# Reordering within a unit: low-half splits one unit later on the vector engine, and qkv ahead of values on the tensor engine

A Trainium2 kernel in raw Bass, reviewed for correctness before it was run.

## The reference

~~~python
import numpy as np
import jax
import jax.numpy as jnp
def _softmax(x, axis=-1):
    return jax.nn.softmax(x, axis=axis)
def _gelu(x):
    return jax.nn.gelu(x, approximate=True)
def _silu(x):
    return jax.nn.silu(x)
def _sigmoid(x):
    return jax.nn.sigmoid(x)
def _layernorm(x, axis=-1, eps=1e-05):
    m = jnp.mean(x, axis=axis, keepdims=True)
    v = jnp.var(x, axis=axis, keepdims=True)
    return (x - m) / jnp.sqrt(v + eps)
def _scatter_add(tgt, idx, src, axis=0):
    return tgt.at[idx].add(src)
def _segment_sum(src, seg, n):
    return jax.ops.segment_sum(src, seg, n)
kernel_name = 'mk_conv_preact_d2_conv_nhwc256_r2_d50e73'
def setup_inputs(seed: int=0):
    np.random.seed(seed)
    _w = jnp.asarray
    def _rec_inputs():
        import jax
        import jax.numpy as jnp
        _gk = jax.random.key(seed)
        x = -8.268e-05 + 0.9999 * jax.random.normal(jax.random.fold_in(_gk, 1), (32, 56, 56, 128), jnp.float32)
        return x
    x = _rec_inputs()
    def _L0_conv_setup():
        import jax, jax.numpy as jnp
        import numpy as np
        WIN = (7, 7)
        SHIFT = (3, 3)
        HEADS = 8
        def _rel_pos_index(wh, ww):
            ch, cw = np.meshgrid(np.arange(wh), np.arange(ww), indexing='ij')
            coords = np.stack([ch, cw]).reshape(2, -1)
            rel = (coords[:, :, None] - coords[:, None, :]).transpose(1, 2, 0)
            rel[:, :, 0] += wh - 1
            rel[:, :, 1] += ww - 1
            rel[:, :, 0] *= 2 * ww - 1
            return rel.sum(-1)
        def _attn_mask(pad_H, pad_W, ws, ss):
            m = np.zeros((pad_H, pad_W))
            h_slices = ((0, -ws[0]), (-ws[0], -ss[0]), (-ss[0], None))
            w_slices = ((0, -ws[1]), (-ws[1], -ss[1]), (-ss[1], None))
            cnt = 0
            for h in h_slices:
                for w in w_slices:
                    m[h[0]:h[1], w[0]:w[1]] = cnt
                    cnt += 1
            m = m.reshape(pad_H // ws[0], ws[0], pad_W // ws[1], ws[1])
            m = m.transpose(0, 2, 1, 3).reshape(-1, ws[0] * ws[1])
            diff = m[:, None, :] - m[:, :, None]
            return np.where(diff != 0, -100.0, 0.0).astype(np.float32)
        key = jax.random.key(seed)
        ks = jax.random.split(key, 6)
        B, H, W, C = (32, 56, 56, 128)
        return {'x': jax.random.normal(ks[0], (B, H, W, C), jnp.float32), 'qkv_weight': jax.random.normal(ks[1], (3 * C, C), jnp.float32) * 0.02, 'qkv_bias': jax.random.normal(ks[2], (3 * C,), jnp.float32) * 0.02, 'proj_weight': jax.random.normal(ks[3], (C, C), jnp.float32) * 0.02, 'proj_bias': jax.random.normal(ks[4], (C,), jnp.float32) * 0.02, 'rel_pos_table': jax.random.normal(ks[5], ((2 * WIN[0] - 1) * (2 * WIN[1] - 1), HEADS), jnp.float32) * 0.02}
    _L0_conv_all = _L0_conv_setup()
    _L0_conv_in = {k: v for k, v in _L0_conv_all.items() if k in ('qkv_weight', 'qkv_bias', 'proj_weight', 'proj_bias', 'rel_pos_table')}
    del _L0_conv_all
    def _L1_conv_setup():
        import jax, jax.numpy as jnp
        import numpy as np
        K_SIZE = 3
        CH_IN = 128
        NFILT = 128
        def _magnitude_aware_weight(w):
            scale = jax.lax.stop_gradient(jnp.mean(jnp.abs(w), axis=(0, 1, 2), keepdims=True))
            bw_no_grad = scale * jnp.sign(w)
            clipped = jnp.clip(w, -1.0, 1.0)
            return jax.lax.stop_gradient(bw_no_grad) - jax.lax.stop_gradient(clipped) + clipped
        key = jax.random.key(seed)
        k1, k2 = jax.random.split(key)
        x = jax.random.normal(k1, (32, 56, 56, CH_IN), dtype=jnp.float32)
        stdv = 1.0 / np.sqrt(K_SIZE * K_SIZE * CH_IN)
        w = jax.random.normal(k2, (K_SIZE, K_SIZE, CH_IN, NFILT), dtype=jnp.float32) * stdv
        pruning_mask = jnp.ones((K_SIZE * K_SIZE * CH_IN, NFILT), dtype=jnp.float32)
        return {'x': x, 'w': w, 'pruning_mask': pruning_mask}
    _L1_conv_all = _L1_conv_setup()
    _L1_conv_in = {k: v for k, v in _L1_conv_all.items() if k in ('w', 'pruning_mask')}
    del _L1_conv_all
    return {'x': x, 'L0_conv_qkv_weight': _L0_conv_in['qkv_weight'], 'L0_conv_qkv_bias': _L0_conv_in['qkv_bias'], 'L0_conv_proj_weight': _L0_conv_in['proj_weight'], 'L0_conv_proj_bias': _L0_conv_in['proj_bias'], 'L0_conv_rel_pos_table': _L0_conv_in['rel_pos_table'], 'L1_conv_w': _L1_conv_in['w'], 'L1_conv_pruning_mask': _L1_conv_in['pruning_mask']}
def reference(x, L0_conv_qkv_weight, L0_conv_qkv_bias, L0_conv_proj_weight, L0_conv_proj_bias, L0_conv_rel_pos_table, L1_conv_w, L1_conv_pruning_mask):
    import jax
    import jax.numpy as jnp
    def _L0_conv_ref(x, qkv_weight, qkv_bias, proj_weight, proj_bias, rel_pos_table):
        import jax, jax.numpy as jnp
        import numpy as np
        WIN = (7, 7)
        SHIFT = (3, 3)
        HEADS = 8
        def _rel_pos_index(wh, ww):
            ch, cw = np.meshgrid(np.arange(wh), np.arange(ww), indexing='ij')
            coords = np.stack([ch, cw]).reshape(2, -1)
            rel = (coords[:, :, None] - coords[:, None, :]).transpose(1, 2, 0)
            rel[:, :, 0] += wh - 1
            rel[:, :, 1] += ww - 1
            rel[:, :, 0] *= 2 * ww - 1
            return rel.sum(-1)
        def _attn_mask(pad_H, pad_W, ws, ss):
            m = np.zeros((pad_H, pad_W))
            h_slices = ((0, -ws[0]), (-ws[0], -ss[0]), (-ss[0], None))
            w_slices = ((0, -ws[1]), (-ws[1], -ss[1]), (-ss[1], None))
            cnt = 0
            for h in h_slices:
                for w in w_slices:
                    m[h[0]:h[1], w[0]:w[1]] = cnt
                    cnt += 1
            m = m.reshape(pad_H // ws[0], ws[0], pad_W // ws[1], ws[1])
            m = m.transpose(0, 2, 1, 3).reshape(-1, ws[0] * ws[1])
            diff = m[:, None, :] - m[:, :, None]
            return np.where(diff != 0, -100.0, 0.0).astype(np.float32)
        B, H, W, C = x.shape
        ws, ss = (list(WIN), list(SHIFT))
        for i in range(2):
            if (H, W)[i] <= ws[i]:
                ws[i] = (H, W)[i]
                ss[i] = 0
        hd = C // HEADS
        pad_b = (ws[0] - H % ws[0]) % ws[0]
        pad_r = (ws[1] - W % ws[1]) % ws[1]
        x = jnp.pad(x, ((0, 0), (0, pad_b), (0, pad_r), (0, 0)))
        pad_H, pad_W = (H + pad_b, W + pad_r)
        shifted = ss[0] + ss[1] > 0
        if shifted:
            x = jnp.roll(x, (-ss[0], -ss[1]), axis=(1, 2))
        nWh, nWw = (pad_H // ws[0], pad_W // ws[1])
        nW, N = (nWh * nWw, ws[0] * ws[1])
        x = x.reshape(B, nWh, ws[0], nWw, ws[1], C).transpose(0, 1, 3, 2, 4, 5).reshape(B * nW, N, C)
        qkv = x @ qkv_weight.T + qkv_bias
        qkv = qkv.reshape(B * nW, N, 3, HEADS, hd).transpose(2, 0, 3, 1, 4)
        q, k, v = (qkv[0], qkv[1], qkv[2])
        q = q * hd ** (-0.5)
        attn = jnp.einsum('whnd,whmd->whnm', q, k)
        rpb = rel_pos_table[np.asarray(_rel_pos_index(ws[0], ws[1]))]
        attn = attn + jnp.transpose(rpb, (2, 0, 1))[None]
        if shifted:
            mask = jnp.asarray(_attn_mask(pad_H, pad_W, ws, ss))
            attn = attn.reshape(B, nW, HEADS, N, N) + mask[None, :, None]
            attn = attn.reshape(B * nW, HEADS, N, N)
        attn = jax.nn.softmax(attn, axis=-1)
        x = jnp.einsum('whnm,whmd->whnd', attn, v).transpose(0, 2, 1, 3).reshape(B * nW, N, C)
        x = x @ proj_weight.T + proj_bias
        x = x.reshape(B, nWh, nWw, ws[0], ws[1], C).transpose(0, 1, 3, 2, 4, 5).reshape(B, pad_H, pad_W, C)
        if shifted:
            x = jnp.roll(x, (ss[0], ss[1]), axis=(1, 2))
        return x[:, :H, :W, :]
    def _L1_conv_ref(x, w, pruning_mask):
        import jax, jax.numpy as jnp
        import numpy as np
        K_SIZE = 3
        CH_IN = 128
        NFILT = 128
        def _magnitude_aware_weight(w):
            scale = jax.lax.stop_gradient(jnp.mean(jnp.abs(w), axis=(0, 1, 2), keepdims=True))
            bw_no_grad = scale * jnp.sign(w)
            clipped = jnp.clip(w, -1.0, 1.0)
            return jax.lax.stop_gradient(bw_no_grad) - jax.lax.stop_gradient(clipped) + clipped
        kernel = _magnitude_aware_weight(w) * pruning_mask.reshape(K_SIZE, K_SIZE, CH_IN, NFILT)
        out = jax.lax.conv_general_dilated(x, kernel, window_strides=(1, 1), padding='SAME', dimension_numbers=('NHWC', 'HWIO', 'NHWC'))
        return out
    def _gn(v, G=32, eps=1e-05):
        B_, H_, W_, C_ = v.shape
        g = v.reshape(B_, H_, W_, G, C_ // G)
        m = jnp.mean(g, axis=(1, 2, 4), keepdims=True)
        s = jnp.var(g, axis=(1, 2, 4), keepdims=True)
        return ((g - m) / jnp.sqrt(s + eps)).reshape(v.shape)
    def _ln_c(v, eps=1e-06):
        m = jnp.mean(v, axis=-1, keepdims=True)
        s = jnp.var(v, axis=-1, keepdims=True)
        return (v - m) / jnp.sqrt(s + eps)
    def _ln_t(v, eps=1e-05):
        m = jnp.mean(v, axis=-1, keepdims=True)
        s = jnp.var(v, axis=-1, keepdims=True)
        return (v - m) / jnp.sqrt(s + eps)
    def _to_tokens(v):
        B_, H_, W_, C_ = v.shape
        return v.reshape(B_, H_ * W_, C_)
    def _from_tokens(t, like):
        return t.reshape(like.shape)
    x = x + _L0_conv_ref(_gn(x), L0_conv_qkv_weight, L0_conv_qkv_bias, L0_conv_proj_weight, L0_conv_proj_bias, L0_conv_rel_pos_table)
    x = x + _L1_conv_ref(_gn(x), L1_conv_w, L1_conv_pruning_mask)
    return x
_drawn_inputs = setup_inputs
def setup_inputs(seed=0):
    import zlib
    import numpy as np
    out = dict(_drawn_inputs(seed))
    spreads = {}
    factors = {'L0_conv_qkv_weight': 6.827,
     'L0_conv_qkv_bias': 8.0,
     'L0_conv_proj_weight': 6.132,
     'L0_conv_proj_bias': 3.231,
     'L0_conv_rel_pos_table': 8.0}
    for name, (base, spread) in spreads.items():
        noise = np.random.default_rng([zlib.crc32(name.encode()), seed]).standard_normal(out[name].shape)
        drawn = base * np.exp(spread * noise) if base else spread * noise
        out[name] = jnp.asarray(drawn.astype(out[name].dtype))
    for name, factor in factors.items():
        out[name] = (out[name] * factor).astype(out[name].dtype)
    return out
~~~

## The kernel before

This version passed the check below.

Parts that the change does not touch are left out, as marked.

~~~python
from contextlib import ExitStack
import concourse.bass as bass
from concourse import mybir
ALU = mybir.AluOpType
ACT = mybir.ActivationFunctionType
AX = mybir.AxisListType
F32 = mybir.dt.float32
F16 = mybir.dt.float16
I32 = mybir.dt.int32
RMAX = bass.bass_isa.ReduceOp.max
IMGS, H, W, C = 32, 56, 56, 128
WIN, SHIFT, HEADS = 7, 3, 8
N = WIN * WIN
HD = C // HEADS
ROWS = H // WIN
NWIN = W // WIN
WP = NWIN // 2
PAIRS = HEADS // 2
UNITS = ROWS * PAIRS
ODD = 64
QP = ODD + N
RT = WIN * W
VW = 2 * HD + 2
TAPS = 9
TILE_ROWS = 8
TILES = H // TILE_ROWS
TP = TILE_ROWS * W
SUB = 4
SP_ = TP // SUB
PIX = H * W
PAD = W + 2
EPS = 1e-5
TINY = 1e-30
RSQRT_SEED = 0x5F3759DF
NEWTON = 3
WRAP = W - SHIFT
LAG_T, LAG_PV = 2, 3
MID, END = 0, 1
OT_AT, PROJ_AT = 7, 9
XC_AT = {3: (1, 3), 4: (3, 5), 5: (5, 6), 7: (0, 1), 8: (6, 7)}
XB_AT = {5: (1, 3), 6: (3, 6), 8: (0, 1), 9: (6, 7)}
G2_JOBS = ((6, END), (7, MID))
CHUNKS, CHUNK_ROWS = 4, H // 4
NORM2_AT = 9
TIN_JOBS = ((10, END), (11, MID), (12, END), (13, MID), (14, END), (16, MID), (18, END))
G1_JOBS = ((20, MID), (21, MID))
NORM1_AT = {22: (0, 1), 23: (2, 3), 24: (4, 5), 25: (6, 7)}
SPLIT_AT = 23
CONV_AT, CONV_STEPS = 12, 4
CONV_PARTS = ((0, 0, 6), (2, 2, 3), (2, 2, 3), (3, 4, 0))
STEADY = 2
def live(i, shift=0):
    return not isinstance(i, int) or 0 <= i + shift < IMGS
def need(eng, sem, value):
# ... lines 55 to 80 left out
def misc_at(i, u, places=(MID, END)):
    return [job[1:] for job in misc_jobs(i if isinstance(i, int) else STEADY) if job[0][0] == u and job[0][1] in places]
def roll_pieces(rows, row0=0):
    cut = min(max(WRAP - row0, 0), rows)
    for a, b in ((0, cut), (cut, rows)):
# ... lines 86 to 88 left out
def build_block(nc, x, wqkv, bqkv, wproj, bproj, table, wconv, prune, ident_d, group_d, parity_d, mask_d, out):
    with ExitStack() as ctx:
        def sb(name, shape, dt=F32):
            return ctx.enter_context(nc.sbuf_tensor(name, shape, dt))
        def pb(name, shape):
            return ctx.enter_context(nc.psum_tensor(name, shape, F32))
        def sem(name):
            return ctx.enter_context(nc.semaphore(name))
# ... lines 97 to 132 left out
        k = sb("k", [128, 2, NWIN, 2, N])
        v = sb("v", [128, 2, NWIN, PAIRS, VW])
        s_sb = sb("s_sb", [128, 4, WP, 2, N])
        s_max = sb("s_max", [128, 4, 2 * WP])
        probs = sb("probs", [128, 2, WP, 2, ODD])
        probsT = sb("probsT", [128, 2, NWIN, N])
        recip = sb("recip", [128, 2, 2 * PAIRS, 2])
        o_sb = sb("o_sb", [128, WP, C])
        oT_hi = sb("oT_hi", [128, WIN, W], F16)
        oT_lo = sb("oT_lo", [128, WIN, W], F16)
        class Norm:
            def __init__(self, name, chunks, uses):
# ... lines 145 to 160 left out
                self.applied = sem(f"{name}_applied")
        gn1, gn2 = Norm("gn1", TILES, ROWS), Norm("gn2", ROWS + 1, CHUNKS)
        const_in = sem("const_in")
        setup_v = sem("setup_v")
# ... lines 165 to 187 left out
        xc_ready = sem("xc_ready")
        tok_hi_ready, tok_lo_ready = sem("tok_hi_ready"), sem("tok_lo_ready")
        pad_hi_ready, pad_lo_ready = sem("pad_hi_ready"), sem("pad_lo_ready")
        conv_ready = sem("conv_ready")
        conv_out = sem("conv_out")
# ... lines 193 to 199 left out
        wc_clip = flat(x_c)[:, TAPS * C:2 * TAPS * C].rearrange("p (t c) -> p t c", c=C)
        wc_sum = flat(x_n)[:, 0:C]
        wc_neg = flat(x_n)[:, C:2 * C]
        wc_absmax = flat(x_n)[:, 2 * C:3 * C]
        wc_chmax = flat(x_n)[:, 3 * C:4 * C]
        wc_inv = flat(x_n)[:, 4 * C:5 * C]
        ones = flat(x_n)[:, 5 * C:6 * C]
        rel_rev = flat(x_a)[:, 0:N * HEADS].rearrange("p (m h) -> p m h", h=HEADS)
        rel = flat(x_a)[:, N * HEADS:2 * N * HEADS].rearrange("p (h m) -> p h m", m=N)
# ... lines 209 to 218 left out
        def _(sp):
# ... lines 220 to 232 left out
            sp.wait_ge(rel_zeroed, 1)
            span = 2 * WIN - 1
            for half in range(2):
                for r1 in range(WIN):
                    src = bass.AP(tensor=table.tensor, offset=table.offset + r1 * span * HEADS,
                                  ap=[[HEADS, WIN], [span * HEADS, WIN], [1, WIN * HEADS]])
                    p0 = ODD * half + r1 * WIN
                    sp.dma_start(rel_rev[p0:p0 + WIN].rearrange("p (r c) h -> p r (c h)", c=WIN), src)\
                        .then_inc(const_in, 16)
            def body(i):
                for u in range(UNITS):
                    for kind, t in misc_at(i, u):
                        if kind == "tin" and live(i, 2):
                            sp.wait_ge(misc_ready, misc_number(i, kind, t) + 1)
                            sp.dma_start(x_in[:, t * SUB:(t + 1) * SUB, :], x_tiles[i + 2, t]).then_inc(x_loaded[t], 16)
# ... lines 248 to 255 left out
        def _(pool):
            pool.wait_ge(channel_max, 1)
            nc.gpsimd.partition_all_reduce(wc_chmax, wc_absmax, 128, RMAX).then_inc(setup_pool, 1)
            def body(i):
                for u in range(UNITS):
                    if live(i):
                        pool.wait_ge(max_ready, i * UNITS + u + 1)
                        s = s_sb[0:QP, u % 4].rearrange("p w h m -> p (w h) m")
                        top = s_max[0:QP, u % 4].unsqueeze(2).to_broadcast((QP, 2 * WP, N))
                        nc.gpsimd.tensor_tensor(s, s, top, ALU.subtract).then_inc(sub_ready, 1)
                    if u in range(NORM2_AT, NORM2_AT + CHUNKS) and live(i, -1):
                        if u == NORM2_AT:
                            pool.wait_ge(gn2.ready, i)
                            pool.wait_ge(xc_ready, i * len(XC_AT))
                            if live(i):
                                pool.wait_ge(tok_lo_ready, (i + 1) * ROWS)
                            pool.sem_inc(pool_held, 1)
                        rows = slice((u - NORM2_AT) * CHUNK_ROWS, (u - NORM2_AT + 1) * CHUNK_ROWS)
                        nc.gpsimd.tensor_scalar(x_n[:, rows, :], x_c[:, rows, :], gn2.y[:], gn2.shift[:], ALU.mult, ALU.add)\
                            .then_inc(gn2.applied, 1)
                    for row in NORM1_AT.get(u, ()):
                        if live(i, 1):
                            if row == 0:
                                pool.wait_ge(gn1.ready, i + 2)
                                need(pool, pad_lo_ready, i * CHUNKS)
                                pool.sem_inc(pool_held, 1)
                            for rows, cols, y0, x0 in roll_pieces(WIN, row * WIN):
                                n, m = rows.stop - rows.start, cols.stop - cols.start
                                rows = slice(row * WIN + rows.start, row * WIN + rows.stop)
                                last = nc.gpsimd.tensor_scalar(x_n[:, rows, cols], x_a[:, y0:y0 + n, x0:x0 + m],
                                                               gn1.y[:], gn1.shift[:], ALU.mult, ALU.add)
                            last.then_inc(gn1.applied, 1)
            over_images(pool, body)
        @block.scalar
        def _(act):
# ... lines 291 to 301 left out
            def misc(i, u, place):
                for kind, t in misc_at(i, u, (place,)):
                    number = misc_number(i, kind, t)
                    if kind == "ot":
                        act.wait_ge(misc_ready, number + 1)
                        nc.scalar.copy(oT_hi[:].rearrange("p r (w c) -> p w r c", c=WIN),
                                       misc_ps[:].rearrange("p (w n) -> p w n", n=ODD)[:, :, 0:N]
                                       .rearrange("p w (r c) -> p w r c", c=WIN)).then_inc(oT_hi_ready, 1)
                    if kind == "tin":
                        act.wait_ge(misc_ready, number + 1)
                        need(act, xa_free, (i + 1) * len(XB_AT))
                        need(act, gn1.applied, (i + 1) * ROWS)
                        nc.scalar.copy(flat(x_a)[:, t * TP:(t + 1) * TP].rearrange("c (s p) -> c s p", s=SUB),
                                       misc_ps[:].rearrange("c (s p) -> c s p", s=SUB)[:, :, 0:SP_])\
# ... lines 316 to 323 left out
            def body(i):
                for u in range(UNITS):
                    if live(i, 0 if u >= 1 else -1):
                        exp_unit(i, i * UNITS + (u - 1), u - 1)
                    if live(i, 0 if u >= LAG_T else -1):
                        evacuate_probsT(i, i * UNITS + (u - LAG_T), u - LAG_T)
                    misc(i, u, MID)
                    r, j = divmod(u, PAIRS)
                    if live(i, 0 if r < ROWS - 1 else 1):
                        number, slot = (i * ROWS + (r + 1)) * 4 + j, (r + 1) % 2
                        act.wait_ge(qkv_ready, number + 1)
                        tokens = qkv_ps[:, 0:RT].rearrange("p (w n) -> p w n", n=N)
                        if j == 0:
                            last = nc.scalar.activation(q[:, slot], tokens, ACT.Identity, bias=q_bias[:], scale=q_scale[:])
                        elif j == 1:
                            for e in range(2):
                                last = nc.scalar.activation(k[:, slot, :, e, :], tokens, ACT.Identity,
                                                            bias=k_bias[:, e:e + 1], scale=k_scale[:, e:e + 1])
                        else:
                            parts = ([(0, 4, 0, 0), (0, 4, 1, 1)] if j == 2 else
                                     [(0, 4, 4, 0), (0, 3, 5, 1), (3, 1, 0, 1)])
                            vals = qkv_ps[:].rearrange("p (w a e d) -> p w a e d", w=NWIN // 2, e=2, d=HD)
                            for b, n, w0, e in parts:
                                half = slice(ODD * e, ODD * e + ODD)
                                last = nc.scalar.copy(v[half, slot, w0:w0 + n, :, e * HD:(e + 1) * HD],
                                                      vals[half, b:b + n, :, e, :])
                        last.then_inc(qkv_free, 1)
                    misc(i, u, END)
                    row = u - SPLIT_AT
                    if 0 <= row < ROWS and live(i, 1):
                        act.wait_ge(gn1.applied, (i + 1) * ROWS + row + 1)
                        need(act, qkv_ready, (i * ROWS + row + 1) * 4)
                        nc.scalar.copy(
                            tok_hi[:, row * NWIN:(row + 1) * NWIN, 0:N].rearrange("p w (r c) -> p w r c", c=WIN),
                            x_n[:, row * WIN:(row + 1) * WIN, :].rearrange("p r (w c) -> p w r c", c=WIN))\
                            .then_inc(tok_hi_ready, 1)
                    chunk = u - (NORM2_AT + 1)
                    if 0 <= chunk < CHUNKS and live(i, -1):
                        act.wait_ge(gn2.applied, (i - 1) * CHUNKS + chunk + 1)
                        need(act, conv_ready, (i - 1) * TILES)
                        y0 = chunk * CHUNK_ROWS
                        nc.scalar.copy(pad_hi[:, 1 + y0:1 + y0 + CHUNK_ROWS, 1:W + 1], x_n[:, y0:y0 + CHUNK_ROWS, :])\
                            .then_inc(pad_hi_ready, 1)
            over_images(act, body)
        @block.vector
        def _(dve):
# ... lines 370 to 376 left out
            dve.sem_inc(rel_zeroed, 1)
            for buf, value in ((tok_hi, 0.0), (tok_lo, 0.0), (pad_hi, 0.0), (pad_lo, 0.0), (v, 0.0), (probs, 0.0),
                               (scores_ps, 0.0), (attn_ps, 1.0)):
                vec.memset(buf[:], value)
# ... lines 381 to 390 left out
            step(vec.tensor_scalar(wc_k, wc_raw, 0.0, None, ALU.is_gt))
            step(vec.scalar_tensor_tensor(out=wc_k, in0=wc_raw, scalar=0.0, in1=wc_k, op0=ALU.is_lt, op1=ALU.subtract))
            step(vec.tensor_tensor(wc_k, wc_k, wc_neg.unsqueeze(1).to_broadcast(wide), ALU.mult))
            step(vec.tensor_scalar(wc_clip, wc_raw, -1.0, 1.0, ALU.max, ALU.min))
            step(vec.tensor_tensor(wc_k, wc_k, wc_clip, ALU.subtract))
            step(vec.tensor_tensor(wc_k, wc_k, wc_clip, ALU.add))
            step(vec.tensor_tensor(wc_k, wc_k, wc_mask, ALU.mult))
# ... lines 398 to 404 left out
            step(vec.tensor_copy(wc_hi[:], wc_k))
            step(vec.tensor_tensor(wc_lo[:], wc_k, wc_hi[:], ALU.subtract))
            dve.wait_ge(setup_pe, 2)
            step(vec.tensor_copy(wc_scale[:], misc_ps[:, 0:1]))
# ... lines 409 to 429 left out
            step(vec.tensor_copy(wT_hi[:], w_f[:]))
            step(vec.tensor_tensor(wT_lo[:], w_f[:], wT_hi[:], ALU.subtract))
            step(vec.tensor_scalar(q_scale[:], w_max[:, 0:1], HD ** -0.5, None, ALU.mult))
            step(vec.tensor_scalar(q_bias[:], b_in[:, 0:1], HD ** -0.5, None, ALU.mult))
# ... lines 434 to 438 left out
            for a in range(2):
                for pair in range(PAIRS):
                    two = rel[0:QP, 2 * pair:2 * pair + 2, :]
                    last = vec.tensor_tensor(bias[0:QP, a, pair], two.unsqueeze(1).to_broadcast((QP, WP, 2, N)),
# ... lines 443 to 450 left out
            def norm_second(gn, img, number):
# ... lines 452 to 454 left out
                dve.wait_ge(gn.mv_ready, img + 1)
                vec.tensor_tensor(gn.dev[:], gn.mv[:, 0:1], gn.mean[:], ALU.subtract).then_inc(gn.var_ready, 1)
                dve.wait_ge(gn.var_ready, img * 3 + 1)
                for c in range(2):
# ... lines 459 to 480 left out
            def body(i):
                for u in range(UNITS):
                    r, rest = divmod(u - OT_AT, PAIRS)
                    if rest == 0 and live(i, 0 if r >= 0 else -1):
                        row = i * ROWS + r
                        dve.wait_ge(attn_ready, (row + 1) * PAIRS)
                        banks = [attn_ps[0:QP, b, 0:2 * PAIRS * VW].rearrange("p (a v) -> p a v", v=VW) for b in range(2)]
                        for b in range(2):
                            last = vec.reciprocal(recip[0:QP, b], banks[b][:, :, 2 * HD:VW])
                        last.then_inc(recip_ready, 1)
                        dve.wait_ge(recip_ready, row + 1)
                        if not isinstance(row, int) or row > 0:
                            turn = i if u >= PAIRS else i - 1
                            dve.wait_ge(misc_ready, misc_number(turn, "ot", (r - 1) % ROWS) + 1)
                        for b in range(2):
                            last = vec.tensor_tensor(
                                o_sb[0:QP, 2 * b:2 * b + 2, :].rearrange("p w (a d) -> p (w a) d", d=HD)
                                .rearrange("p (a e) d -> p a e d", e=2),
                                banks[b][:, :, 0:2 * HD].rearrange("p a (e d) -> p a e d", d=HD),
                                recip[0:QP, b].unsqueeze(3).to_broadcast((QP, 2 * PAIRS, 2, HD)), ALU.mult)
                        last.then_inc(attn_norm, 1)
                    for t in range(TILES):
                        turn, at = tile_done(t)
                        if u == at and live(i, -1 - turn):
                            img = i - 1 - turn
                            dve.wait_ge(conv_ready, img * TILES + t + 1)
                            dve.wait_ge(xc_ready, (img + 1) * len(XC_AT))
                            if t > 0 or not isinstance(img, int) or img > 0:
                                before = i - turn + (tile_done(t - 1)[0] if t > 0 else tile_done(TILES - 1)[0] - 1)
                                dve.wait_ge(misc_ready, misc_number(before, "tout", (t - 1) % TILES) + 1)
                            vec.scalar_tensor_tensor(out=result[:], in0=conv_ps[:, 0:TP], scalar=wc_scale[:],
                                                     in1=flat(x_c)[:, t * TP:(t + 1) * TP], op0=ALU.mult, op1=ALU.add)\
                                .then_inc(conv_out, 1)
                    if live(i):
                        g = i * UNITS + u
                        dve.wait_ge(scores_ready, g + 1)
                        need(dve, probs_ready, g - 3)
                        edge = int(u // PAIRS == ROWS - 1)
                        vec.tensor_tensor(s_sb[0:QP, u % 4].rearrange("p w h m -> p (w h m)"),
                                          scores_ps[0:QP, u % 2, 0:WP * 2 * N],
                                          bias[0:QP, edge, u % PAIRS].rearrange("p w h m -> p (w h m)"), ALU.add)\
                            .then_inc(biased, 1)
                        dve.wait_ge(biased, g + 1)
                        vec.tensor_reduce(s_max[0:QP, u % 4], s_sb[0:QP, u % 4].rearrange("p w h m -> p (w h) m"),
                                          AX.X, ALU.max).then_inc(max_ready, 1)
                    if u in XC_AT and live(i, -1):
                        t0, t1 = XC_AT[u]
                        need(dve, conv_out, (i - 2) * TILES + t1)
                        vec.tensor_copy(flat(x_c)[:, t0 * TP:t1 * TP], flat(x_b)[:, t0 * TP:t1 * TP]).then_inc(xc_ready, 1)
                    if u in XB_AT and live(i):
                        t0, t1 = XB_AT[u]
                        copied = [tiles[1] for tiles in XC_AT.values()].index(t1) + 1
                        need(dve, xc_ready, (i - 1) * len(XC_AT) + copied)
                        need(dve, gn2.stat, i * (ROWS + 1) - (2 if 0 < t0 and t1 < TILES else 0))
                        vec.tensor_scalar(flat(x_b)[:, t0 * TP:t1 * TP], flat(x_a)[:, t0 * TP:t1 * TP],
                                          out_bias[:], None, ALU.add).then_inc(xa_free, 1)
                    for kind, t in misc_at(i, u):
                        number = misc_number(i, kind, t)
                        if kind == "ot":
                            row = i * ROWS + (t if u >= OT_AT else t - ROWS)
                            dve.wait_ge(oT_hi_ready, row + 1)
                            vec.tensor_tensor(oT_lo[:].rearrange("p r (w c) -> p w r c", c=WIN),
                                              misc_ps[:].rearrange("p (w n) -> p w n", n=ODD)[:, :, 0:N]
                                              .rearrange("p w (r c) -> p w r c", c=WIN),
                                              oT_hi[:].rearrange("p r (w c) -> p w r c", c=WIN), ALU.subtract)\
                                .then_inc(misc_free, 1)
                        if kind == "proj":
                            dve.wait_ge(misc_ready, number + 1)
                            if t == 0:
                                dve.wait_ge(xa_free, (i + 1) * len(XB_AT))
                            pieces = list(roll_pieces(WIN, t * WIN))
                            proj = misc_ps[:, 0:RT].rearrange("p (r w) -> p r w", w=W)
                            for rows, cols, y0, x0 in pieces:
                                n, m = rows.stop - rows.start, cols.stop - cols.start
                                at = x_b[:, y0:y0 + n, x0:x0 + m]
                                last = vec.scalar_tensor_tensor(out=at, in0=proj[:, rows, cols], scalar=w_max[:, 3:4],
                                                                in1=at, op0=ALU.mult, op1=ALU.add)
                            last.then_inc(misc_free, 1)
                            dve.wait_ge(misc_free, number + 1)
                            spans = sorted({(y0, rows.stop - rows.start) for rows, _, y0, _ in pieces}, reverse=True)
                            for n, (y0, height) in enumerate(spans):
                                vec.bn_stats(gn2.stats[:, t + n, :], flat(x_b)[:, y0 * W:(y0 + height) * W])\
                                    .then_inc(gn2.stat, 1)
                            if t == ROWS - 1:
                                norm_first(gn2, i - 1)
                        if kind == "tin":
                            dve.wait_ge(misc_free, number + 1)
                            vec.bn_stats(gn1.stats[:, t, :], flat(x_a)[:, t * TP:(t + 1) * TP]).then_inc(gn1.stat, 1)
                            if t == TILES - 1:
                                norm_first(gn1, i + 1)
                        if kind in ("gn1", "gn2"):
                            gn, img = (gn1, i + 1) if kind == "gn1" else (gn2, i - 1)
                            if t == 0:
                                norm_second(gn, img, number)
                            else:
                                norm_third(gn, img, number, norm_steps)
                    row = u - SPLIT_AT
                    if 0 <= row < ROWS and live(i, 1):
                        dve.wait_ge(tok_hi_ready, (i + 1) * ROWS + row + 1)
                        at = slice(row * NWIN, (row + 1) * NWIN)
                        vec.tensor_tensor(
                            tok_lo[:, at, 0:N].rearrange("p w (r c) -> p w r c", c=WIN),
                            x_n[:, row * WIN:(row + 1) * WIN, :].rearrange("p r (w c) -> p w r c", c=WIN),
                            tok_hi[:, at, 0:N].rearrange("p w (r c) -> p w r c", c=WIN), ALU.subtract)\
                            .then_inc(tok_lo_ready, 1)
                    chunk = u - (NORM2_AT + 1)
                    if 0 <= chunk < CHUNKS and live(i, -1):
                        dve.wait_ge(pad_hi_ready, (i - 1) * CHUNKS + chunk + 1)
                        rows = slice(chunk * CHUNK_ROWS, (chunk + 1) * CHUNK_ROWS)
                        inner = slice(1 + rows.start, 1 + rows.stop)
                        vec.tensor_tensor(pad_lo[:, inner, 1:W + 1], x_n[:, rows, :], pad_hi[:, inner, 1:W + 1],
                                          ALU.subtract).then_inc(pad_lo_ready, 1)
            over_images(dve, body)
        @block.tensor
        def _(pe):
            mm = nc.tensor.matmul
            pe.wait_ge(const_in, 16 * N_CONST)
            pe.wait_ge(tap_sums, 1)
            mm(misc_ps[:, 0:C], ones, wc_sum, start=True, stop=True).then_inc(setup_pe, 1)
            pe.wait_ge(channel_max_all, 1)
            nc.tensor.transpose(misc_ps[:, 0:C], wc_chmax, ident[:]).then_inc(setup_pe, 1)
            pe.wait_ge(qkv_scaled, 1)
            for t in range(3):
                nc.tensor.transpose(misc_ps[:, t * C:(t + 1) * C], w_f[:, t, :], ident[:])
            nc.tensor.transpose(misc_ps[:, 3 * C:4 * C], w_in[:, 3, :], ident[:]).then_inc(setup_pe, 1)
            pe.wait_ge(proj_turned, 1)
            nc.tensor.transpose(misc_ps[:, 0:C], w_f[:, 3, :], ident[:])
            mm(misc_ps[:, C:C + 2], w_in[:, 3, :], bv2[:], start=True, stop=True).then_inc(setup_pe, 1)
            pe.wait_ge(proj_scaled, 1)
            nc.tensor.transpose(misc_ps[:, 0:C], w_in[:, 3, :], ident[:]).then_inc(setup_pe, 1)
            pe.wait_ge(setup_done, 1)
            def three(out_ps, pairs_of_parts):
                for n, (w, t) in enumerate(pairs_of_parts):
                    last = mm(out_ps, w, t, start=(n == 0), stop=(n == 2))
                return last
            def scores(i, u):
                g, (r, pair) = i * UNITS + u, divmod(u, PAIRS)
                if pair == 0:
                    pe.wait_ge(qkv_free, (i * ROWS + r) * 4 + 2)
                need(pe, biased, g - 1)
                at = slice(pair * 32, pair * 32 + 32)
                for w in range(NWIN):
                    p0 = ODD * (w % 2)
                    last = mm(scores_ps[p0:p0 + N, u % 2, (w // 2) * 2 * N:(w // 2 + 1) * 2 * N],
                              q[at, r % 2, w, :], k[at, r % 2, w].rearrange("p e m -> p (e m)"), start=True, stop=True)
                last.then_inc(scores_ready, 1)
            def turn_probs(i, u):
                g = i * UNITS + u
                pe.wait_ge(probs_ready, g + 1)
                need(pe, probsT_sb, g)
                for w in range(WP):
                    last = nc.tensor.transpose(probsT_ps[:, w * 128:w * 128 + QP],
                                               probs[0:QP, u % 2, w].rearrange("p e m -> p (e m)"), ident[0:QP, 0:QP])
                last.then_inc(probsT_ready, 1)
            def values(i, u):
                g, (r, pair) = i * UNITS + u, divmod(u, PAIRS)
                pe.wait_ge(probsT_sb, g + 1)
                if pair == 0:
                    pe.wait_ge(qkv_free, (i * ROWS + r) * 4 + 4)
                    need(pe, attn_norm, i * ROWS + r)
                for w in range(NWIN):
                    p0, wp = ODD * (w % 2), w // 2
                    at = (wp % 2) * PAIRS * VW + pair * VW
                    last = mm(attn_ps[p0:p0 + N, wp // 2, at:at + VW], probsT[:, u % 2, w, :], v[:, r % 2, w, pair, :],
                              start=True, stop=True)
                last.then_inc(attn_ready, 1)
            def qkv(i, u):
                r, j = divmod(u, PAIRS)
                row = (r + 1) % ROWS
                number = (i * ROWS + (r + 1)) * 4 + j
                need(pe, qkv_free, number)
                if j == 0:
                    pe.wait_ge(tok_lo_ready, i * ROWS + (r + 1) + 1)
                wins = slice(row * NWIN, (row + 1) * NWIN)
                if j < 2:
                    hi, lo = tok_hi[:, wins, 0:N], tok_lo[:, wins, 0:N]
                    last = three(qkv_ps[:, 0:RT].rearrange("p (w n) -> p w n", n=N),
                                 ((wT_hi[:, j, :], hi), (wT_hi[:, j, :], lo), (wT_lo[:, j, :], hi)))
                else:
                    runs = [(b * C, slice(0, 128), (j - 2) * 4 + b) for b in range(4)]
                    if j == 3:
                        runs[3:] = [(3 * C, slice(0, ODD), NWIN - 1), (3 * C, slice(ODD, 128), 0)]
                    for col, parts, w in runs:
                        at, width = (row * NWIN + w) * ODD, parts.stop - parts.start
                        hi, lo = (t[:].rearrange("p w n -> p (w n)")[:, at:at + width] for t in (tok_hi, tok_lo))
                        last = three(qkv_ps[parts, col:col + C],
                                     ((hi, wT_hi[:, 2, :]), (lo, wT_hi[:, 2, :]), (hi, wT_lo[:, 2, :])))
                last.then_inc(qkv_ready, 1)
            def misc(i, u, kind, t):
# ... lines 670 to 681 left out
                if kind == "ot":
                    pe.wait_ge(attn_norm, i * ROWS + (t + 1 if u >= OT_AT else t + 1 - ROWS))
                    for w in range(WP):
                        last = nc.tensor.transpose(misc_ps[:, w * 128:w * 128 + QP], o_sb[0:QP, w, :], ident[0:QP, 0:QP])
                if kind == "proj":
                    hi, lo = (o[:].rearrange("p r w -> p (r w)") for o in (oT_hi, oT_lo))
                    last = three(misc_ps[:, 0:RT], ((wT_hi[:, 3, :], hi), (wT_hi[:, 3, :], lo), (wT_lo[:, 3, :], hi)))
                if kind in ("gn1", "gn2"):
                    gn, img = (gn1, i + 1) if kind == "gn1" else (gn2, i - 1)
                    if t == 0:
                        pe.wait_ge(gn.mv_ready, img + 1)
                    else:
                        pe.wait_ge(gn.var_ready, (img + 1) * 3)
                    last = mm(misc_ps[:, 0:2], group[:], gn.mv[:] if t == 0 else gn.var[:], start=True, stop=True)
                last.then_inc(misc_ready, 1)
            def conv(i, u, place):
                turn = 0 if u >= CONV_AT else 1
                k, at = divmod(u + turn * UNITS - CONV_AT, CONV_STEPS)
                img = i - 1 - turn
                if k >= TILES or not live(img):
                    return
                first = sum(map(sum, CONV_PARTS[:at])) + sum(CONV_PARTS[at][:place])
                chunks = img * CHUNKS + min((k + 1) * TILE_ROWS, H - 1) // CHUNK_ROWS + 1
                for n in range(first, first + CONV_PARTS[at][place]):
                    part, tap = divmod(n, TAPS)
                    if n == 0:
                        need(pe, conv_out, img * TILES + k)
                        pe.wait_ge(pad_hi_ready, chunks)
                    if n == TAPS:
                        pe.wait_ge(pad_lo_ready, chunks)
                    w, p = ((wc_hi, pad_hi), (wc_hi, pad_lo), (wc_lo, pad_hi))[part]
                    dy, dx = divmod(tap, 3)
                    y0 = k * TILE_ROWS + dy
                    last = mm(conv_ps[:, 0:TP].rearrange("p (r w) -> p r w", w=W), w[:, tap, :],
                              p[:, y0:y0 + TILE_ROWS, dx:dx + W], start=(n == 0), stop=(n == 3 * TAPS - 1))
                    if n == 3 * TAPS - 1:
                        last.then_inc(conv_ready, 1)
            def body(i):
                for u in range(UNITS):
                    if live(i):
                        scores(i, u)
                    conv(i, u, 0)
                    if live(i, 0 if u >= LAG_T else -1):
                        turn_probs(i if u >= LAG_T else i - 1, (u - LAG_T) % UNITS)
                    for job in misc_at(i, u, (MID,)):
                        misc(i, u, *job)
                    conv(i, u, 1)
                    if live(i, 0 if u >= LAG_PV else -1):
                        values(i if u >= LAG_PV else i - 1, (u - LAG_PV) % UNITS)
                    if live(i, 0 if u // PAIRS < ROWS - 1 else 1):
                        qkv(i, u)
                    conv(i, u, 2)
                    for job in misc_at(i, u, (END,)):
                        misc(i, u, *job)
            over_images(pe, body)
N_CONST = 12 + 2 * WIN
_INS = ["x", "L0_conv_qkv_weight", "L0_conv_qkv_bias", "L0_conv_proj_weight", "L0_conv_proj_bias",
        "L0_conv_rel_pos_table", "L1_conv_w", "L1_conv_pruning_mask"]
def _constants():
    import numpy as np
    c = np.arange(C)
    ident = np.eye(C, dtype=np.float32)
    group = (c[:, None] // 4 == c[None, :] // 4).astype(np.float32) / 4
    parity = np.stack([(c // HD) % 2 == e for e in range(2)], axis=1).astype(np.float32)
    side = np.zeros((H, W))
    cuts = ((0, H - WIN), (H - WIN, H - SHIFT), (H - SHIFT, H))
    for a, (y0, y1) in enumerate(cuts):
        for b, (x0, x1) in enumerate(cuts):
            side[y0:y1, x0:x1] = 3 * a + b
    mask = np.zeros((128, 2, WP, N), np.float32)
    for a, row in enumerate((0, ROWS - 1)):
        for w in range(NWIN):
            s = side[row * WIN:(row + 1) * WIN, w * WIN:(w + 1) * WIN].reshape(-1)
            p0 = ODD * (w % 2)
            mask[p0:p0 + N, a, w // 2] = np.where(s[:, None] != s[None, :], -100.0, 0.0)
    return {"ident": ident, "group": group, "parity": parity, "mask": mask}
def kernel(**inputs):
    import numpy as _np
    import concourse.bacc as _bacc
    from concourse import mybir as _mybir
    from concourse.bass_utils import run_bass_kernel_spmd as _run
    nc = _bacc.Bacc("TRN2", target_bir_lowering=False, num_devices=1)
    arrays, args = {}, []
    for name, a in [(n, inputs[n]) for n in _INS] + list(_constants().items()):
        a = _np.ascontiguousarray(a)
        arrays[f"in_{name}_dram"] = a
        args.append(nc.dram_tensor(f"in_{name}_dram", a.shape, _mybir.dt.from_np(a.dtype), kind="ExternalInput").ap())
    args.append(nc.dram_tensor("out_0_dram", (IMGS, H, W, C), F32, kind="ExternalOutput").ap())
    build_block(nc, *args)
    r = _run(nc, [arrays], core_ids=[0])
    return r.results[0]["out_0_dram"]
~~~

## The change

The change loosens two places where an in-order engine stalls on a neighbour. On the vector engine the `tok_lo` and `pad_lo` subtractions move one unit later and ahead of the misc jobs, so the `tok_hi` and `pad_hi` copies they need were issued in the scalar engine's previous unit. On the tensor engine `qkv` is issued before `values`, so the projection for the next window row no longer queues behind the wait for `probsT_sb` and `attn_norm`. The arithmetic and the semaphore counts are meant to stay as they were.

~~~diff
--- before.py
+++ after.py
@@ -533,8 +533,24 @@
                         need(dve, xc_ready, (i - 1) * len(XC_AT) + copied)
                         need(dve, gn2.stat, i * (ROWS + 1) - (2 if 0 < t0 and t1 < TILES else 0))
                         vec.tensor_scalar(flat(x_b)[:, t0 * TP:t1 * TP], flat(x_a)[:, t0 * TP:t1 * TP],
                                           out_bias[:], None, ALU.add).then_inc(xa_free, 1)
+                    row = u - (SPLIT_AT + 1)
+                    if 0 <= row < ROWS and live(i, 1):
+                        dve.wait_ge(tok_hi_ready, (i + 1) * ROWS + row + 1)
+                        at = slice(row * NWIN, (row + 1) * NWIN)
+                        vec.tensor_tensor(
+                            tok_lo[:, at, 0:N].rearrange("p w (r c) -> p w r c", c=WIN),
+                            x_n[:, row * WIN:(row + 1) * WIN, :].rearrange("p r (w c) -> p w r c", c=WIN),
+                            tok_hi[:, at, 0:N].rearrange("p w (r c) -> p w r c", c=WIN), ALU.subtract)\
+                            .then_inc(tok_lo_ready, 1)
+                    chunk = u - (NORM2_AT + 2)
+                    if 0 <= chunk < CHUNKS and live(i, -1):
+                        dve.wait_ge(pad_hi_ready, (i - 1) * CHUNKS + chunk + 1)
+                        rows = slice(chunk * CHUNK_ROWS, (chunk + 1) * CHUNK_ROWS)
+                        inner = slice(1 + rows.start, 1 + rows.stop)
+                        vec.tensor_tensor(pad_lo[:, inner, 1:W + 1], x_n[:, rows, :], pad_hi[:, inner, 1:W + 1],
+                                          ALU.subtract).then_inc(pad_lo_ready, 1)
                     for kind, t in misc_at(i, u):
                         number = misc_number(i, kind, t)
                         if kind == "ot":
                             row = i * ROWS + (t if u >= OT_AT else t - ROWS)
@@ -573,24 +589,8 @@
                             if t == 0:
                                 norm_second(gn, img, number)
                             else:
                                 norm_third(gn, img, number, norm_steps)
-                    row = u - SPLIT_AT
-                    if 0 <= row < ROWS and live(i, 1):
-                        dve.wait_ge(tok_hi_ready, (i + 1) * ROWS + row + 1)
-                        at = slice(row * NWIN, (row + 1) * NWIN)
-                        vec.tensor_tensor(
-                            tok_lo[:, at, 0:N].rearrange("p w (r c) -> p w r c", c=WIN),
-                            x_n[:, row * WIN:(row + 1) * WIN, :].rearrange("p r (w c) -> p w r c", c=WIN),
-                            tok_hi[:, at, 0:N].rearrange("p w (r c) -> p w r c", c=WIN), ALU.subtract)\
-                            .then_inc(tok_lo_ready, 1)
-                    chunk = u - (NORM2_AT + 1)
-                    if 0 <= chunk < CHUNKS and live(i, -1):
-                        dve.wait_ge(pad_hi_ready, (i - 1) * CHUNKS + chunk + 1)
-                        rows = slice(chunk * CHUNK_ROWS, (chunk + 1) * CHUNK_ROWS)
-                        inner = slice(1 + rows.start, 1 + rows.stop)
-                        vec.tensor_tensor(pad_lo[:, inner, 1:W + 1], x_n[:, rows, :], pad_hi[:, inner, 1:W + 1],
-                                          ALU.subtract).then_inc(pad_lo_ready, 1)
             over_images(dve, body)
         @block.tensor
         def _(pe):
             mm = nc.tensor.matmul
@@ -725,12 +725,12 @@
                         turn_probs(i if u >= LAG_T else i - 1, (u - LAG_T) % UNITS)
                     for job in misc_at(i, u, (MID,)):
                         misc(i, u, *job)
                     conv(i, u, 1)
+                    if live(i, 0 if u // PAIRS < ROWS - 1 else 1):
+                        qkv(i, u)
                     if live(i, 0 if u >= LAG_PV else -1):
                         values(i if u >= LAG_PV else i - 1, (u - LAG_PV) % UNITS)
-                    if live(i, 0 if u // PAIRS < ROWS - 1 else 1):
-                        qkv(i, u)
                     conv(i, u, 2)
                     for job in misc_at(i, u, (END,)):
                         misc(i, u, *job)
             over_images(pe, body)
~~~

## The check

The check is the build for the chip, then a run in the instruction-level simulator with its race detector on. The run must end, and the outputs must be finite and agree with the reference within bounds. The ways it can end:

A. it passes
B. a data race: two accesses to the same memory (SBUF, PSUM or DRAM) that nothing orders, a PSUM bank conflict among them
C. a semaphore race: a wait that different increments can meet, or an increment or clear that is not ordered with a wait and can change what the wait sees
D. deadlock or hang: instructions wait on each other for ever, whether the build finds the cycle, the simulator stops, or the run times out
E. NaN or inf turns up in an output or on the way
F. wrong values: finite, but they differ from the reference by more than the check allows
G. a read of memory that was never written or still holds another tile's data, or an access out of bounds
H. the build refuses the kernel: no space, an operand or instruction that the hardware rules do not allow, or a check of the builder such as low-precision accumulation
I. the chip stops the program with an error

## The review, before the run

Constants: ROWS 8, PAIRS 4, UNITS 32, LAG_PV 3, SPLIT_AT 23, NORM2_AT 9.

**Vector engine, `tok_lo`.** Rows 0 to 7 now run at u = 24 to 31, so all eight still fall inside the body. The wait `tok_hi_ready >= (i+1)*ROWS+row+1` is met by the scalar engine at u-1. The first consumer is `qkv` at u = 28 (row 0 of the next image), then u = 0 (row 1) and u = 4 (row 2). The producers are at 24, 25 and 26. Overwriting the old `tok_lo` is still ordered through `tok_hi_ready`, because the scalar engine first needs `qkv_ready` at `(i*ROWS+row+1)*4`. Safe.

**Vector engine, `pad_lo`.** Chunks run at u = 11 to 14. Conv tile 0 reaches n = 9 at u = 13 and needs chunk 0, written at u = 11. Tile 1 starts at u = 16 and needs chunk 1, written at u = 12. The old image's reads end at u = 7, and `need(act, conv_ready, (i-1)*TILES)` guards `pad_hi`, hence `pad_lo`. Safe.

**`x_n` reuse.** Pool waits `tok_lo_ready >= (i+1)*ROWS` before norm 2 and `pad_lo_ready >= i*CHUNKS` before norm 1. Both counts are unchanged and still follow the last read. Safe.

**Deadlock.** `qkv` at u needs `qkv_free` from the scalar engine's unit u-1. That unit needs tensor work already issued and vector work of earlier units. `values` for pair 0 needs `attn_norm` from the vector engine at u = 4r+3, which needs `values` issued at tensor unit 4r+2. No cycle found.

**`q` and `k` slots.** Their reader is `scores`. Row r-1 was read by u = 4r-1, and the scalar engine overwrites that slot from u = 4r after `qkv_ready`. Safe.

**PSUM.** `qkv` and `values` write separate tensors, `qkv_ps` and `attn_ps`. `qkv_free` and `attn_norm` still guard their reuse. Safe.

**`v` slots: least trust.** `v` has two slots by row parity. At unit u = 4r+2 (j = 2) the scalar engine writes `v[half, slot, w0:w0+n, :, ...]` with `slot = (r+1) % 2`, covering every pair. Its visible guard is `act.wait_ge(qkv_ready, number + 1)`.

The previous contents of that slot are row r-1. Their last reader is `values` for row r-1, pair 3, which is unit 4(r-1)+3 = 4r-1. With LAG_PV = 3 the tensor engine issues it in unit 4r+2, the same unit as `qkv` j = 2. It reads `v[:, (r-1) % 2, w, 3, :]`, the same slot.

Before the change, `values` came first in that unit. The increment on the last `qkv` matmul therefore implied those reads were finished, and this program order was the write-after-read guard. Now `qkv` comes first. `qkv_ready` can release the scalar engine's copy while `values` has yet to read, or is stalled on its own waits.

Concretely, in image 0 at u = 6, `qkv` j = 2 finishes and the scalar engine starts writing row 2's values into slot 0. The tensor engine then runs `values` for unit 3, reading row 0's values from slot 0.

Other possible guards:
- `probsT` has two slots, so the left-out evacuation of unit 4r needs `values` only up to 4r-2, an `attn_ready` of 4r-1. The endangered read brings it to 4r.
- `turn_probs` in that unit precedes both calls, so `probsT_ready` does not help.
- No MID misc job falls at u = 4r+2, and MID jobs precede `qkv` in any case.
- `attn_norm` for row r-1 comes only at u = 4r+3, and the scalar copy does not wait on it.

The j = 3 copy at u = 4r+3 is safe, since `values` 4r-1 was issued before that `qkv`. The j = 2 copy has no order. Even if timing lets the matmuls read first and the numbers come out right, a happens-before detector reports the pair.

Numerics and shapes are unchanged.

Chances: A 8, B 83, C 2, D 3, E 0.5, F 2.5, G 0.5, H 0.25, I 0.25 (percent).

Forecast: B

## The result

The version failed with a data race.

~~~text
RaceCondition: Single-core race (core 0)
WRITE(v) without proper synchronization with prior op READ(v) which is PE instruction #224, but this WRITE is only synchronized with PE instructions through #223.
Prior Instruction I-5943 :  PE Matmult wait:S[probsT_sb]>=4 out=[dt.float32@attn_ps_set+102:[[1024, 49], [1, 34]]] in=[dt.float32@v_set+102:[[2176, 128], [1, 34]], dt.float32@probsT_set+392:[[784, 128], [1, 49]]] start_tensor_calc=True stop_tensor_calc=True tile_size=(128, 64) tile_position=(0, 0) 
Current Instruction I-961 : ACT TensorCopy wait:S[qkv_ready]>=11 out=[dt.float32@v_set:[[2176, 64], [34, 16], [1, 16]]] in=[dt.float32@qkv_ps_set:[[512, 64], [32, 16], [1, 16]]] 
~~~

## The repair

A later version passed the same check. Against the failing version:

~~~diff
--- before.py
+++ after.py
@@ -720,21 +720,25 @@
                 for u in range(UNITS):
                     if live(i):
                         scores(i, u)
                     conv(i, u, 0)
                     if live(i, 0 if u >= LAG_T else -1):
                         turn_probs(i if u >= LAG_T else i - 1, (u - LAG_T) % UNITS)
                     for job in misc_at(i, u, (MID,)):
                         misc(i, u, *job)
                     conv(i, u, 1)
+                    late = (u - LAG_PV) % PAIRS == 0
+                    have_values = live(i, 0 if u >= LAG_PV else -1)
+                    if have_values and not late:
+                        values(i if u >= LAG_PV else i - 1, (u - LAG_PV) % UNITS)
                     if live(i, 0 if u // PAIRS < ROWS - 1 else 1):
                         qkv(i, u)
-                    if live(i, 0 if u >= LAG_PV else -1):
+                    if have_values and late:
                         values(i if u >= LAG_PV else i - 1, (u - LAG_PV) % UNITS)
                     conv(i, u, 2)
                     for job in misc_at(i, u, (END,)):
                         misc(i, u, *job)
             over_images(pe, body)
 N_CONST = 12 + 2 * WIN
 _INS = ["x", "L0_conv_qkv_weight", "L0_conv_qkv_bias", "L0_conv_proj_weight", "L0_conv_proj_bias",
         "L0_conv_rel_pos_table", "L1_conv_w", "L1_conv_pruning_mask"]
 def _constants():
~~~

## Why

**The fault.** It comes from the tensor-engine hunk, which places `qkv(i, u)` ahead of `values(...)` in every unit.

`v` has two slots, chosen by row parity. In unit u = 4r+2, `qkv` runs with j = 2. The scalar engine then copies the new value rows with `v[half, slot, w0:w0+n, :, ...]`, where `slot = (r + 1) % 2`, after `act.wait_ge(qkv_ready, number + 1)`.

With `LAG_PV` = 3, the tensor engine runs `values` for unit 4r-1 in that same unit. This is pair 3 of row r-1. It reads `v[:, r % 2, w, pair, :]` for its own row, which is the same slot.

In the earlier version `values` came first. `qkv_ready` is raised by the last `qkv` matmul, so reaching the count also meant the reads of `v` were done. No other visible wait carried that order. With the calls swapped, the count can be reached before the reads are done.

**The message, counted out.**
- The write waits for `qkv_ready` >= 11, so `number` = 10. In image 0 this gives r+1 = 2, j = 2 and u = 6. Its output starts at `v_set` offset 0, which is slot 0, on 64 partitions. It covers 16 blocks of stride 34: four windows by four pairs.
- The read waits for `probsT_sb` >= 4, so it belongs to `values(0, 3)`, which is also issued at u = 6. Its `v_set+102` is 3*34: slot 0, window 0, pair 3. `probsT_set+392` is 8*49, slot 1, window 0. This is the first matmul of that call.
- The write is ordered through tensor instruction #223, and the read is #224. This fits the last `qkv` matmul followed directly by the first `values` matmul.

The swap is present from the first unit, but u = 2 of image 0 has no `values` call. So u = 6 is the first unit with j = 2 where the pair can meet.

**The repair.** It defines `late = (u - LAG_PV) % PAIRS == 0`, true at u = 3, 7, 11 and so on. In all other units `values` is again issued before `qkv`. The line that removes the race is `if have_values and not late:`, through its effect at u = 4r+2: `qkv_ready` once more implies that row r-1 has been read. This restores a real order on the engine; it does not hide the pair from the checker.

Where `late` holds, u = 4r+3, the call is pair 0 of row r. It reads slot r % 2, while the j = 3 copy writes slot (r+1) % 2. `values` may therefore follow `qkv` there, and this is the call that carries the `attn_norm` wait. The swap thus survives where that wait sits.

At u = 4r and 4r+1, j is 0 or 1 and the scalar engine writes `q` or `k`, not `v`. By the code, restoring the old order there is not needed for this race. A version that restores it only at u = 4r+2 was not run.

**Unrelated.** The moved `tok_lo` and `pad_lo` blocks on the vector engine are unchanged by the repair, and the repaired version passed with them.

**Not settled.** The run stopped at the first report, so it does not show whether any output value was wrong.

## On a chip

Yes, it could do harm: the engines run independently, and the Trainium skill's page "Trainium Architecture — The Big Picture" calls unsynchronised access to the same memory a real hazard. A scalar copy that overtakes the matmuls would feed row r+1's values into row r-1's pair 3, giving finite wrong numbers without an error. Whether the timing allows it is not shown: `values` follows `qkv` directly and, by the call order on the scalar engine, should have little left to wait for.

## The review in hindsight

The review was right in letter and place. The deciding step was to set the slot's last reader beside its next writer: "With LAG_PV = 3 the tensor engine issues it in unit 4r+2, the same unit as `qkv` j = 2." From there it saw that program order had been the guard. Its example, u = 6 of image 0 in slot 0 with `values` for unit 3, is the pair in the message. It also ruled out `probsT`, `turn_probs` and `attn_norm` as substitute guards.

One statement is loose. It says the copy may run while `values` "is stalled on its own waits". For pair 3 the only wait is `probsT_sb`, and the scalar body calls the evacuation for unit 4r-1 in its unit 4r+1, ahead of the copy. The evacuation's body is left out, but by that call order a long stall there is unlikely. The missing order remains, and so does the verdict.

## What to carry to other kernels

Before swapping two calls on one engine, list the semaphores that the later call raises and ask which earlier reads that increment also vouched for. A producer's ready count may be the only thing that holds the next writer off a buffer the neighbouring call reads. Check it per slot and per trip: here one unit in four lost an order it needed, while the unit with the `attn_norm` wait kept the swap in the version that passed.
